# A change to a kernel

A Trainium2 kernel in raw Bass. Each change is traced through the code before it is run; then its result is given, and at the end why.

## The inputs

The reference program's inputs, by name, type and shape:

~~~text
x: float32 [32, 100, 128]
ctx_1024: float32 [32, 1444, 128]
mask_Bx1xSxS2_ik1: int32 [32, 1, 100, 1444]
mask_BxSxS2_ik1: int32 [32, 100, 1444]
mask_B_ik0: int32 [32]
g_xattn: float32 [4]
g_ffn: float32 [4]
L0_xattn_Wq: float32 [128, 128]
L0_xattn_bq: float32 [128]
L0_xattn_Wk: float32 [128, 128]
L0_xattn_bk: float32 [128]
L0_xattn_Wv: float32 [128, 128]
L0_xattn_bv: float32 [128]
L0_xattn_Wo: float32 [128, 128]
L0_xattn_bo: float32 [128]
L0_ffn_router_w: float32 [8, 128]
L0_ffn_rg: float32 [8, 128, 512]
L0_ffn_ru: float32 [8, 128, 512]
L0_ffn_rd: float32 [8, 512, 128]
L0_ffn_sg: float32 [128, 1024]
L0_ffn_su: float32 [128, 1024]
L0_ffn_sd: float32 [1024, 128]
L1_xattn_W_v: float32 [8, 8]
L1_xattn_W_o: float32 [128, 128]
L1_ffn_gw: float32 [128, 32]
L1_ffn_gb: float32 [32]
L1_ffn_w1: float32 [32, 128, 64]
L1_ffn_b1: float32 [32, 64]
L1_ffn_w3: float32 [32, 128, 64]
L1_ffn_b3: float32 [32, 64]
L1_ffn_w2: float32 [32, 64, 128]
L1_ffn_b2: float32 [32, 128]
L1_ffn_sw1: float32 [128, 128]
L1_ffn_sb1: float32 [128]
L1_ffn_sw3: float32 [128, 128]
L1_ffn_sb3: float32 [128]
L1_ffn_sw2: float32 [128, 128]
L1_ffn_sb2: float32 [128]
L2_xattn_Wq: float32 [128, 128]
L2_xattn_bq: float32 [128]
L2_xattn_Wk: float32 [128, 128]
L2_xattn_bk: float32 [128]
L2_xattn_Wv: float32 [128, 128]
L2_xattn_bv: float32 [128]
L2_xattn_ln_gamma: float32 [128]
L2_xattn_ln_beta: float32 [128]
L2_ffn_router_w: float32 [8, 128]
L2_ffn_gate_w: float32 [8, 352, 128]
L2_ffn_up_w: float32 [8, 352, 128]
L2_ffn_down_w: float32 [8, 128, 352]
L3_xattn_Wq: float32 [128, 128]
L3_xattn_Wk: float32 [128, 128]
L3_xattn_Wv: float32 [128, 128]
L3_xattn_Wo: float32 [128, 128]
L3_ffn_W_r: float32 [128, 128]
L3_ffn_W_k: float32 [128, 128]
L3_ffn_W_v: float32 [128, 128]
L3_ffn_mu_r: float32 [128]
L3_ffn_mu_k: float32 [128]
~~~

## The kernel

This version passes the check below. Parts that the changes do not touch are left out, as marked.

~~~python
import numpy as np
from contextlib import ExitStack
import concourse.bass as bass
from concourse import mybir
F32 = mybir.dt.float32
F32R = mybir.dt.float32r
BF16 = mybir.dt.bfloat16
I32 = mybir.dt.int32
ALU = mybir.AluOpType
ACT = mybir.ActivationFunctionType
AX = mybir.AxisListType
B = 32
S = 100
D = 128
KEYS = 1444
HEADS = 16
DK = D // HEADS
GROUPS = 4
HALF = HEADS // 2
KT = -(-KEYS // D)
# ... lines 21 to 24 left out
BLK = 4
TOK = BLK * S
NBLK = B // BLK
# ... lines 28 to 35 left out
def apart(eng, passed):
    eng.sem_inc(passed, 1)
class Memory:
# ... lines 39 to 41 left out
    def sb(self, name, shape, dt=F32):
        return self.ctx.enter_context(self.nc.sbuf_tensor(f"{self.prefix}_{name}", shape, dt))
    def ps(self, name, shape, dt=F32):
        return self.ctx.enter_context(self.nc.psum_tensor(f"{self.prefix}_{name}", shape, dt))
    def sem(self, name):
        self.sems.append(self.nc.alloc_semaphore(f"{self.prefix}_{name}"))
        return self.sems[-1]
# ... lines 49 to 65 left out
def rstd_steps(nc, dve, step, st, mean, rstd, tmp, var_ready, root_ready, eps):
    me, mo, m2e, m2o = st[:, :, 1], st[:, :, 4], st[:, :, 2], st[:, :, 5]
    ve, t, y = tmp[:, 0, :], tmp[:, 1, :], tmp[:, 2, :]
    step(nc.vector.tensor_tensor(t, me, mo, ALU.add))
    step(nc.vector.tensor_scalar(mean, t, 0.5, None, ALU.mult))
    step(nc.vector.tensor_tensor(t, me, mo, ALU.subtract))
    step(nc.vector.scalar_tensor_tensor(t, t, 0.25, t, ALU.mult, ALU.mult))
    step(nc.vector.tensor_tensor(ve, m2e, m2o, ALU.add))
    step(nc.vector.scalar_tensor_tensor(ve, ve, 1.0 / D, t, ALU.mult, ALU.add))
    nc.vector.tensor_scalar(ve, ve, eps, None, ALU.add).then_inc(var_ready, 1)
    dve.wait_ge(root_ready, 1)
    step(nc.vector.reciprocal(y, tmp[:, 3, :]))
    step(nc.vector.tensor_tensor(t, y, y, ALU.mult))
    step(nc.vector.tensor_tensor(t, t, ve, ALU.mult))
    step(nc.vector.tensor_scalar(t, t, -0.5, 1.5, ALU.mult, ALU.add))
    step(nc.vector.tensor_tensor(rstd, y, t, ALU.mult))
def layernorm_transposed(nc, name, x, xnT, ident):
    with ExitStack() as ctx:
        m = Memory(nc, ctx, name)
        st = m.sb("stats", [S, B, 6])
        mean = m.sb("mean", [S, B])
        rstd = m.sb("rstd", [S, B])
        tmp = m.sb("tmp", [S, 4, B])
        xn = m.sb("xn", [S, 2, BLK, D])
        pt = [m.ps(f"pt{i}", [D, TOK]) for i in range(2)]
        dve_step = m.sem("dve_step")
        var_ready = m.sem("var_ready")
        root_ready = m.sem("root_ready")
        xn_ready = m.sem("xn_ready")
        turned = m.sem("turned")
        stored = m.sem("stored")
        block = ctx.enter_context(nc.Block())
        @block.vector
        def _(dve):
            steps = [0]
            def step(ins):
                steps[0] += 1
                ins.then_inc(dve_step, 1)
                dve.wait_ge(dve_step, steps[0])
            with dve.Fori(0, NBLK) as n:
                for j in range(BLK):
                    nc.vector.bn_stats(st[:, n * BLK + j, :], x[:, n * BLK + j, :]).then_inc(dve_step, 1)
            steps[0] += B
            dve.wait_ge(dve_step, steps[0])
            rstd_steps(nc, dve, step, st, mean[:, :], rstd[:, :], tmp, var_ready, root_ready, 1e-5)
            with dve.Fori(0, NBLK // 2) as n:
                for p in range(2):
                    dve.wait_ge(turned, n * 2 * BLK + (p + 1) * BLK)
                    for j in range(BLK):
                        b = (n * 2 + p) * BLK + j
                        nc.vector.tensor_scalar(xn[:, p, j, :], x[:, b, :], mean[:, bass.ds(b, 1)],
                                                rstd[:, bass.ds(b, 1)], ALU.subtract, ALU.mult).then_inc(xn_ready, 1)
        @block.scalar
        def _(act):
            act.wait_ge(var_ready, 1)
            nc.scalar.activation(tmp[:, 3, :], tmp[:, 0, :], ACT.Sqrt).then_inc(root_ready, 1)
            with act.Fori(0, NBLK // 2) as n:
                for p in range(2):
                    act.wait_ge(turned, n * 2 * BLK + (p + 3) * BLK)
                    nc.scalar.activation(xnT[:, bass.ds((n * 2 + p) * TOK, TOK)], pt[p][:, :],
                                         ACT.Copy).then_inc(stored, 1)
        @block.tensor
        def _(pe):
            pe.sem_inc(turned, 2 * BLK)
            pe.sem_inc(stored, 2)
            with pe.Fori(0, NBLK // 2) as n:
                for p in range(2):
                    pe.wait_ge(stored, n * 2 + p + 1)
                    for j in range(BLK):
                        pe.wait_ge(xn_ready, (n * 2 + p) * BLK + j + 1)
                        nc.tensor.transpose(pt[p][:, j * S:(j + 1) * S], xn[:, p, j, :],
                                            ident[0:S, 0:S]).then_inc(turned, 1)
RING = 3
LEAD = 16
def attention_phase(nc, name, x, xnT, ident, w, dram, scale, gate, mask=None, lens=None):
    with ExitStack() as ctx:
        m = Memory(nc, ctx, name)
        sb, ps, sem = m.sb, m.ps, m.sem
# ... lines 144 to 162 left out
        stack = sb("stack", [D, 2, GROUPS, KEYS], F32R)
        v_aug = sb("v_aug", [D, 2, KT, HEADS, 16])
# ... lines 165 to 169 left out
        nmsp = sb("nmsp", [S, 2, 32], F32R)
        nsb = sb("nsb", [D, S])
# ... lines 172 to 177 stand in the diff
        special = mask is not None or lens is not None
        if special:
# ... lines 180 to 200 left out
            loads += [(vl_i[:, :], lens.partition_broadcast(D)), (keyno[:, :], w["keyno"]),
                      (iota_q[:, :], w["iota"].partition_broadcast(S))]
# ... lines 203 to 208 stand in the diff
        ctx_in = [sem(f"ctx_in{i}") for i in range(2)]
        stack_in = [[sem(f"stack_in{i}{h}") for h in range(2)] for i in range(2)]
# ... lines 211 to 213 left out
        ones_ready = sem("ones_ready")
# ... lines 215 to 218 left out
        qneg_ready = sem("qneg_ready")
        pv_done = sem("pv_done")
# ... lines 221 to 226 stand in the diff
            nneg_ready, em_ready = sem("nneg_ready"), sem("em_ready")
        if lens is not None:
# ... lines 229 to 231 left out
        CONSTS = 6 + (1 if lens is not None else 0)
# ... lines 233 to 276 left out
        def p_ring(*job):
            return p_mx[mx_turn[job] % RING]
# ... lines 279 to 297 left out
        def _(sp):
            def stack_load(b, h):
# ... lines 300 to 302 left out
                for g in (2 * h, 2 * h + 1):
                    for part, src in enumerate((khi, klo, khi)):
                        sp.dma_start(stack[32 * part:32 * part + 32, b % 2, g, :].bitcast(F32),
# ... lines 306 to 342 left out
        def _(pool):
# ... lines 344 to 350 stand in the diff
                pool.tensor_tensor(klo[:, :], kf[:, :], khi[:, :].bitcast(F32), ALU.subtract).then_inc(klo_ready, 1)
            def q_low(b):
                pool.wait_ge(qs_ready, b + 1)
                pool.wait_ge(klo_ready, b + 1)
                pool.tensor_tensor(qs[64:96, :, :], qf[64:96, :, :], qs[64:96, :, :].bitcast(F32),
                                   ALU.subtract).then_inc(ql_ready, 1)
# ... lines 357 to 394 left out
            for b in range(B):
# ... lines 396 to 403 left out
                if b + 1 < B:
# ... lines 405 to 412 stand in the diff
                if job == "k0" and b > 0:
# ... lines 414 to 418 left out
                for i, dst in enumerate((kf, khi)):
# ... lines 420 to 422 left out
                    else:
                        ins = act.activation(dst_, src, ACT.Copy)
                ins.then_inc(sc_free, 1)
            def q_round(b):
                taken(act, "q", b)
                wait_some(act, qblk_ready, 2 * b)
                act.activation(qs[:, :, :], qf[:, :, :], ACT.Copy).then_inc(qs_ready, 1)
            def v_evac(job, b):
# ... lines 431 to 436 left out
                for i in range(n):
                    ins = act.activation(v_aug[:, b % 2, o + 4 * i:o + 4 * i + 4, :, 0:DK],
                                         p_slot(job, b)[:, i, :].rearrange("p (t h d) -> p t h d", t=4, h=HEADS),
                                         ACT.Copy)
                ins.then_inc(sc_free, 1)
            def pv_evac(b, h):
# ... lines 443 to 445 left out
                act.activation(osb[:, h, :], p_pv[:, 0:2 * S], ACT.Copy).then_inc(pv_out, 1)
# ... lines 447 to 459 left out
            def pen_make(b):
# ... lines 461 to 465 left out
                act.activation(pen[:, b % 2, :, :], gone[:, b % 2, :, :], ACT.Copy, scale=FAR).then_inc(pen_ready, 1)
            def em_make(b, h):
# ... lines 468 to 471 left out
                act.activation(em[:, b % 2, HALF * h:HALF * h + HALF], nneg[:, h, :], ACT.Exp,
# ... lines 473 to 478 stand in the diff
            pen_make(0)
# ... lines 480 to 508 left out
        def _(dve):
            steps = {"at": 0}
            def step(ins):
# ... lines 512 to 519 stand in the diff
            if mask is not None:
                step(nc.vector.tensor_copy(identb[:, :], ident[:, :]))
# ... lines 522 to 527 stand in the diff
                step(nc.vector.tensor_tensor(kbias[:, :, :], bc(keyno[:, :], 1, B), bc(vl[:, :], 2, KT), ALU.is_ge))
                nc.vector.tensor_scalar(kbias[:, :, :], kbias[:, :, :], -1.0e6, None, ALU.mult).then_inc(consts_ready, 1)
            dve.wait_ge(consts_ready, CONSTS)
# ... lines 531 to 572 left out
            def negate_max(b, h):
# ... lines 574 to 579 left out
                nc.vector.tensor_tensor(nmsp[:, h, HEADS + HALF * h:HEADS + HALF * h + HALF], nm[:, h, :],
                                        hi.bitcast(F32), ALU.subtract).then_inc(negm_ready, 1)
# ... lines 582 to 599 left out
            def normalise(b):
# ... lines 601 to 606 left out
                turned = p_ring("out", b)[0:S, :].rearrange("p (a t c) -> p a t c", a=2, c=32)
# ... lines 608 to 621 left out
                dve.sem_inc(mx_free, 1)
                dve.sem_inc(norm_ready, 1)
# ... lines 624 to 669 left out
            normalise(B - 1)
            concat_copy(B - 1)
# ... lines 672 to 679 stand in the diff
            def slot(*job):
                wait_some(pe, sc_free, sc_turn[job] - 1)
# ... lines 682 to 697 left out
            def q_proj(b):
                to = ring("q", b)
                for g in range(GROUPS):
                    ins = pe.matmul(to[0:96, g * S:(g + 1) * S], wq[:, g, :], xnT[:, b * S:(b + 1) * S],
                                    start=True, stop=True)
                ins.then_inc(mx_full, 1)
            def u_proj(b):
# ... lines 705 to 707 left out
                for t in range(KT):
                    r = D if t < KT - 1 else LAST
                    ins = pe.matmul(to[0:S, 0:HEADS * 9].rearrange("p (h d) -> p h d", h=HEADS),
                                    gone[0:r, b % 2, t, :], v_aug[0:r, b % 2, t, :, 0:9],
# ... lines 712 to 718 left out
            def max_mm(k):
# ... lines 720 to 730 left out
                pe.matmul(to[0:S, 0:n], qblk[0:96, b % 2, HALF * h + head, :], stack[0:96, b % 2, g, o:o + n],
                          start=True, stop=True).then_inc(mx_full, 1)
            def score_mm(b, u):
# ... lines 734 to 740 left out
                for g in range(2):
                    out_ = to[0:r, g, 0:4 * S]
                    ins = pe.matmul(out_, stack[:, b % 2, 2 * h + g, kt * D:kt * D + r],
# ... lines 744 to 749 left out
            def pv_mm(b, u):
# ... lines 751 to 755 left out
                for t in range(4):
                    head = HALF * h + 2 * t
                    ins = pe.matmul(p_pv[32 * t:32 * t + 32, 0:2 * S],
                                    v_aug[0:r, b % 2, kt, head:head + 2, :].rearrange("p h d -> p (h d)"),
# ... lines 760 to 774 left out
            def out_proj(b):
# ... lines 776 to 779 left out
                    ins = pe.matmul(to[0:S, 0:D], ones_row[:, :], bo[:, :], start=False, stop=True)
# ... lines 781 to 786 stand in the diff
            if mask is not None:
# ... lines 788 to 849 left out
def packed_attention_phase(nc, name, x, xnT, ident, w, dram, scale, gate, lens=None):
    with ExitStack() as ctx:
        m = Memory(nc, ctx, name)
        sb, ps, sem = m.sb, m.ps, m.sem
# ... lines 854 to 872 left out
        stack = sb("stack", [D, 2, GROUPS, KEYS], F32R)
        v_aug = sb("v_aug", [D, 2, KT, HEADS, 16])
# ... lines 875 to 881 left out
        nsb = sb("nsb", [D, D])
# ... lines 883 to 888 stand in the diff
        if lens is not None:
# ... lines 890 to 899 left out
                      (iota_q[:, :], w["iota"].partition_broadcast(D))]
# ... lines 901 to 906 stand in the diff
        ctx_in = [sem(f"ctx_in{i}") for i in range(2)]
# ... lines 908 to 911 left out
        ones_ready = sem("ones_ready")
# ... lines 913 to 916 left out
        qneg_ready = sem("qneg_ready")
        pv_done = sem("pv_done")
# ... lines 919 to 924 stand in the diff
        LOADED = 16 * len(loads)
        CONSTS = 8 + (1 if lens is not None else 0)
# ... lines 927 to 980 left out
        def p_ring(*job):
            return p_mx[mx_turn[job] % RING]
# ... lines 983 to 1001 left out
        def _(sp):
            def stack_load(b, h):
# ... lines 1004 to 1006 left out
                for g in (2 * h, 2 * h + 1):
                    for part, src in enumerate((khi, klo, khi)):
                        sp.dma_start(stack[32 * part:32 * part + 32, b % 2, g, :].bitcast(F32),
# ... lines 1010 to 1030 left out
        @block.gpsimd
        def _(pool):
# ... lines 1033 to 1039 stand in the diff
                pool.tensor_tensor(klo[:, :], kf[:, :], khi[:, :].bitcast(F32), ALU.subtract).then_inc(klo_ready, 1)
            def q_low(b):
                pool.wait_ge(qs_ready, b + 1)
                pool.wait_ge(klo_ready, b + 1)
                pool.tensor_tensor(qs[64:96, :, :], qf[64:96, :, :], qs[64:96, :, :].bitcast(F32),
                                   ALU.subtract).then_inc(ql_ready, 1)
# ... lines 1046 to 1082 left out
            for b in range(B):
# ... lines 1084 to 1090 left out
                    q_spread(b + 2, 0)
                if b + 1 < B:
# ... lines 1093 to 1100 stand in the diff
                if job == "k0" and b > 0:
                    act.wait_ge(klo_ready, b)
# ... lines 1103 to 1106 left out
                for i, dst in enumerate((kf, khi)):
# ... lines 1108 to 1110 left out
                    else:
                        ins = act.activation(dst_, src, ACT.Copy)
                ins.then_inc(sc_free, 1)
            def q_round(b):
# ... lines 1115 to 1117 left out
                act.activation(qs[:, :, :], qf[:, :, :], ACT.Copy).then_inc(qs_ready, 1)
            def v_evac(job, b):
# ... lines 1120 to 1123 left out
                for i in range(n):
                    ins = act.activation(v_aug[:, b % 2, o + 4 * i:o + 4 * i + 4, :, 0:DK],
                                         p_slot(job, b)[:, i, :].rearrange("p (t h d) -> p t h d", t=4, h=HEADS),
                                         ACT.Copy)
                ins.then_inc(sc_free, 1)
            def pv_evac(b, h):
# ... lines 1130 to 1132 left out
                act.activation(osb[:, h, :], p_pv[:, 0:2 * S], ACT.Copy).then_inc(pv_out, 1)
            def exps(b, u):
# ... lines 1135 to 1143 left out
                    act.activation(out_, in_, ACT.Exp, bias=kbias[0:rows, b:b + 1, kt], scale=scale).then_inc(sc_free, 1)
                else:
# ... lines 1146 to 1151 stand in the diff
            k_evac("k0", 1)
            k_evac("k12", 1)
# ... lines 1154 to 1173 left out
        def _(dve):
            steps = {"at": 0}
            def step(ins):
# ... lines 1177 to 1184 stand in the diff
            nc.vector.memset(ones_row[:, :], 1.0).then_inc(consts_ready, 1)
            dve.wait_ge(weights_in, LOADED)
# ... lines 1187 to 1192 stand in the diff
                step(nc.vector.tensor_tensor(kbias[:, :, :], bc(keyno[:, :], 1, B), bc(vl[:, :], 2, KT), ALU.is_ge))
                nc.vector.tensor_scalar(kbias[:, :, :], kbias[:, :, :], -1.0e6, None, ALU.mult).then_inc(consts_ready, 1)
            dve.wait_ge(consts_ready, CONSTS)
# ... lines 1196 to 1230 left out
            def negate_max(b, h):
# ... lines 1232 to 1239 left out
                nc.vector.tensor_tensor(nmsp[:, h, HEADS + HALF * h:HEADS + HALF * h + 2 * PACKED + 1], nm[:, h, :],
                                        hi.bitcast(F32), ALU.subtract).then_inc(negm_ready, 1)
# ... lines 1242 to 1255 left out
            def normalise(b):
# ... lines 1257 to 1259 left out
                turned = p_ring("out", b)[0:S, :].rearrange("p (a t c) -> p a t c", a=2, c=32)
# ... lines 1261 to 1268 left out
                dve.sem_inc(mx_free, 1)
                dve.sem_inc(norm_ready, 1)
# ... lines 1271 to 1318 left out
            concat_copy(B - 1)
# ... lines 1320 to 1327 stand in the diff
            def slot(*job):
# ... lines 1329 to 1345 left out
            def q_proj(b):
                to = ring("q", b)
                for g in range(GROUPS):
                    ins = pe.matmul(to[0:96, g * S:(g + 1) * S], wq[:, g, :], xnT[:, b * S:(b + 1) * S],
# ... lines 1350 to 1356 left out
            def max_mm(job):
# ... lines 1358 to 1367 left out
                pe.matmul(to[:, 0:n], qblk[0:96, b % 2, at:at + D], stack[0:96, b % 2, g, o:o + n],
                          start=True, stop=True).then_inc(mx_full, 1)
            def left_mm(job):
# ... lines 1371 to 1379 left out
                for g in range(GROUPS):
                    ins = pe.matmul(to[0:GROUPS * LEFT, 0:n], qleft[:, GROUPS * LEFT * g:GROUPS * LEFT * (g + 1)],
                                    stack[0:96, b % 2, g, o:o + n], start=(g == 0), stop=(g == GROUPS - 1))
                ins.then_inc(mx_full, 1)
            def score_mm(b, u):
# ... lines 1385 to 1389 left out
                for g in range(2):
                    out_ = to[0:r, g, 0:4 * S]
                    at = 4 * S * (2 * h + g)
                    ins = pe.matmul(out_, stack[:, b % 2, 2 * h + g, kt * D:kt * D + r], qblk[:, b % 2, at:at + 4 * S],
                                    start=True, stop=True)
                ins.then_inc(sc_full, 1)
            def pv_mm(b, u):
# ... lines 1397 to 1401 left out
                for t in range(4):
                    head = HALF * h + 2 * t
                    ins = pe.matmul(p_pv[32 * t:32 * t + 32, 0:2 * S],
                                    v_aug[0:r, b % 2, kt, head:head + 2, :].rearrange("p h d -> p (h d)"),
# ... lines 1406 to 1420 left out
            def out_proj(b):
# ... lines 1422 to 1425 left out
                    ins = pe.matmul(to[0:S, 0:D], ones_row[:, :], bo[:, :], start=False, stop=True)
# ... lines 1427 to 1432 stand in the diff
            for g in range(LEAD):
# ... lines 1434 to 1490 left out
def dispatched_ffn_phase(nc, name, x, ident, w, gate, rows_by_slot, rows_by_token):
# ... lines 1492 to 1501 left out
    with ExitStack() as ctx:
        m = Memory(nc, ctx, name)
        sb, ps, sem = m.sb, m.ps, m.sem
# ... lines 1505 to 1509 left out
        before_ = sb("before", [S, S])
        lower = sb("lower", [S, 8, 8])
        st = sb("stats", [S, B, 6])
        mean = sb("mean", [S, B])
        rstd = sb("rstd", [S, B])
        rms = sb("rms", [S, B])
        tmp = sb("tmp", [S, 4, B])
# ... lines 1517 to 1560 left out
        dve_step = sem("dve_step")
        var_ready, root_ready = sem("var_ready"), sem("root_ready")
        xn_ready, copied, turned = sem("xn_ready"), sem("copied"), sem("turned")
# ... lines 1564 to 1678 left out
        def _(pool):
# ... lines 1680 to 1682 left out
            pool.sem_inc(blank_made, 1)
# ... lines 1684 to 1710 left out
        def _(act):
            act.wait_ge(var_ready, 1)
            act.activation(tmp[:, 3, :], tmp[:, 0, :], ACT.Sqrt).then_inc(root_ready, 1)
            act.wait_ge(var_ready, 2)
            act.activation(tmp[:, 3, :], tmp[:, 0, :], ACT.Sqrt).then_inc(root_ready, 1)
            def split_x(mth):
                act.wait_ge(turned, mth + 1)
                if mth < NBLK:
# ... lines 1719 to 1721 left out
                    act.activation(xT[:, mth % 2, :], p_t[:, 0:TOK], ACT.Copy).then_inc(xT_ready, 1)
                elif mth >= NBLK + 2:
                    act.wait_ge(gu_ready, final(mth - 2) + 1)
                act.activation(x_splits(mth)[0], p_t[:, 0:width(mth)], ACT.Copy).then_inc(xh_ready, 1)
            def copy_rows(n):
                act.wait_ge(xn_ready, BLK * (n + 1))
                act.activation(sent[:, BLK * n:BLK * (n + 1), 1, 0:D], sent[:, BLK * n:BLK * (n + 1), 0, 0:D],
                               ACT.Copy).then_inc(copied, 1)
# ... lines 1730 to 1732 left out
            def round_weights(p):
# ... lines 1734 to 1738 left out
                act.activation(wg_hi[:, at:at + PART, :], whole[:, p % 2, 0, :, :], ACT.Copy).then_inc(rounded, 1)
                act.activation(wu_hi[:, at:at + PART, :], whole[:, p % 2, 1, :, :], ACT.Copy).then_inc(rounded, 1)
                act.activation(wd_hi[:, at:at + PART, :], whole[:, p % 2, 2, :, :], ACT.Copy).then_inc(rounded, 1)
            def round_hidden(g):
# ... lines 1743 to 1746 left out
                act.activation(hh[:, g % 2, 0:n], hb[:, g % NH, 0:n], ACT.Copy).then_inc(hh_ready, 1)
            def result(mth):
# ... lines 1749 to 1751 left out
                act.activation(yT[:, 0:width(mth)], p_y[:, 0:width(mth)], ACT.Copy).then_inc(yT_ready, 1)
# ... lines 1753 to 1781 left out
        def _(dve):
            steps = {"at": 0}
            def mark(ins):
                steps["at"] += 1
                ins.then_inc(dve_step, 1)
            def step(ins):
                mark(ins)
                dve.wait_ge(dve_step, steps["at"])
            for b in range(B):
                mark(nc.vector.bn_stats(st[:, b, :], x[:, b, :]))
            dve.wait_ge(dve_step, B)
# ... lines 1793 to 1798 left out
            nc.vector.tensor_scalar(v, t, eps, None, ALU.add).then_inc(var_ready, 1)
            def normalise(n):
                if n == NBLK - 1:
                    dve.wait_ge(inited, 48)
                for j in range(BLK):
                    b = n * BLK + j
                    nc.vector.tensor_scalar(sent[:, b, 0, 0:D], x[:, b, :], mean[:, b:b + 1], rstd[:, b:b + 1],
                                            ALU.subtract, ALU.mult).then_inc(xn_ready, 1)
            normalise(0)
            normalise(1)
            dve.wait_ge(root_ready, 2)
# ... lines 1810 to 1814 left out
            def low_x(mth):
# ... lines 1816 to 1818 left out
                nc.vector.tensor_tensor(lo, src, hi.bitcast(F32), ALU.subtract).then_inc(xl_ready, 1)
            def softmax_start(q):
# ... lines 1821 to 1824 left out
                nc.vector.tensor_tensor(prob[:, :, :], prob[:, :, :], bc(col[:, 0, :], 2, E),
                                        ALU.subtract).then_inc(shifted_ready, 1)
            def choose(q):
# ... lines 1828 to 1842 left out
                dve.wait_ge(dve_step, steps["at"])
# ... lines 1844 to 1860 left out
            def split_weights(p):
                at = part_home(p)
                for k, (low, upper) in enumerate(((wg_lo, wg_hi), (wu_lo, wu_hi), (wd_lo, wd_hi))):
                    dve.wait_ge(rounded, 3 * p + k + 1)
                    nc.vector.tensor_tensor(low[:, at:at + PART, :], whole[:, p % 2, k, :, :],
                                            upper[:, at:at + PART, :].bitcast(F32), ALU.subtract).then_inc(w_split, 1)
# ... lines 1867 to 1872 left out
            def hidden_low(g):
                n = width(group(g))
                dve.wait_ge(hh_ready, g + 1)
                nc.vector.tensor_tensor(hl[:, g % 2, 0:n], hb[:, g % NH, 0:n], hh[:, g % 2, 0:n].bitcast(F32),
                                        ALU.subtract).then_inc(hl_ready, 1)
# ... lines 1878 to 1921 left out
        def _(pe):
            def turn(mth):
# ... lines 1924 to 1927 left out
                if mth < NBLK:
                    for j in range(BLK):
                        pe.wait_ge(xn_ready, BLK * mth + j + 1)
# ... lines 1931 to 1936 left out
                ins.then_inc(turned, 1)
# ... lines 1938 to 2015 left out
def grouped_ffn_phase(nc, name, x, ident, w, gate, scratch):
# ... lines 2017 to 2025 left out
    with ExitStack() as ctx:
        m = Memory(nc, ctx, name)
        sb, ps, sem = m.sb, m.ps, m.sem
# ... lines 2029 to 2037 left out
        st = sb("stats", [S, B, 6])
        mean = sb("mean", [S, B])
        rstd = sb("rstd", [S, B])
        tmp = sb("tmp", [S, 4, B])
        xn = sb("xn", [S, 2, BLK, D])
# ... lines 2043 to 2072 left out
        dve_step = sem("dve_step")
        var_ready, root_ready = sem("var_ready"), sem("root_ready")
        xn_ready, turned = sem("xn_ready"), sem("turned")
# ... lines 2076 to 2224 left out
        def _(dve):
            steps = {"at": 0}
# ... lines 2227 to 2435 left out
def sorted_ffn_phase(nc, name, x, ident, w, gate, rows_by_slot, rows_by_token):
    E = 8
    I = 352
# ... lines 2439 to 2446 left out
    with ExitStack() as ctx:
        m = Memory(nc, ctx, name)
        sb, ps, sem = m.sb, m.ps, m.sem
# ... lines 2450 to 2452 left out
        before_ = sb("before", [S, S])
        lower = sb("lower", [D, E, E])
        rev = sb("rev", [S, E])
        st = sb("stats", [S, B, 6])
        mean, rstd, tmp = sb("mean", [S, B]), sb("rstd", [S, B]), sb("tmp", [S, 4, B])
# ... lines 2458 to 2502 left out
        dve_step = sem("dve_step")
        var_ready, root_ready = sem("var_ready"), sem("root_ready")
        xn_ready, turned, xT_ready, logits_ready = sem("xn_ready"), sem("turned"), sem("xT_ready"), sem("logits_ready")
# ... lines 2506 to 2642 left out
        def _(dve):
            steps = {"at": 0}
# ... lines 2645 to 2711 left out
            def hidden_low(u):
                r = CH[u % NC_][1]
                dve.wait_ge(hh_ready, u + 1)
                nc.vector.tensor_tensor(hl[0:r, u % 2, :], hb[0:r, u % NH, :], hh[0:r, u % 2, :].bitcast(F32),
                                        ALU.subtract).then_inc(hl_ready, 1)
# ... lines 2717 to 2726 left out
            dve.sem_inc(total_ready, 1)
# ... lines 2728 to 2751 left out
        def _(pe):
            def turn_x(n):
                if n > 0:
                    pe.wait_ge(xT_ready, n)
                for j in range(BLK):
                    pe.wait_ge(xn_ready, BLK * n + j + 1)
                    ins = pe.transpose(p_t[:, j * S:(j + 1) * S], sent[:, BLK * n + j, 0:D], ident[0:S, 0:S])
                ins.then_inc(turned, 1)
# ... lines 2760 to 2849 left out
def wide_attention_phase(nc, name, x, xnT, ident, w, dram, gate):
# ... lines 2851 to 2855 left out
    with ExitStack() as ctx:
        m = Memory(nc, ctx, name)
        sb, ps, sem = m.sb, m.ps, m.sem
# ... lines 2859 to 2881 left out
        st = sb("stats", [S, B, 6])
        mean, rstd, tmp = sb("mean", [S, B]), sb("rstd", [S, B]), sb("tmp", [S, 4, B])
# ... lines 2884 to 2895 left out
        turned, turned_out, pv_done, oT_ready = sem("turned"), sem("turned_out"), sem("pv_done"), sem("oT_ready")
        wv_done, con_ready, dve_step = sem("wv_done"), sem("con_ready"), sem("dve_step")
        var_ready, root_ready = sem("var_ready"), sem("root_ready")
# ... lines 2899 to 2952 left out
        def _(act):
# ... lines 2954 to 2959 left out
            def qk_out(b):
# ... lines 2961 to 2966 left out
                act.activation(qbk[:, b % 4:b % 4 + 1], p_q[0:S, 2 * S:2 * S + 1], ACT.Copy).then_inc(qk_ready, 1)
            def exponential(b):
                act.wait_ge(shift_ready, b + 1)
                if b >= 2:
                    act.wait_ge(turned, 3 * (b - 1))
# ... lines 2972 to 2975 left out
            def turned_copy(b, g):
                act.wait_ge(turned, 3 * b + g + 1)
# ... lines 2978 to 2980 left out
                act.activation(probsT[:, g, 0:n], p_t[(3 * b + g) % 2][:, 0:n], ACT.Copy).then_inc(turned_out, 1)
            def root(i):
                act.wait_ge(var_ready, i + 1)
                lo, hi = PARTS[i]
                act.activation(tmp[:, 3, lo:hi], tmp[:, 0, lo:hi], ACT.Sqrt).then_inc(root_ready, 1)
# ... lines 2986 to 3001 left out
        def _(dve):
            steps = {"at": 0}
            def step(ins):
                steps["at"] += 1
                ins.then_inc(dve_step, 1)
                dve.wait_ge(dve_step, steps["at"])
# ... lines 3008 to 3042 left out
            def deviations(i):
# ... lines 3044 to 3052 left out
                nc.vector.tensor_scalar(ve, ve, 1e-5, None, ALU.add).then_inc(var_ready, 1)
            def scales(i):
# ... lines 3055 to 3057 left out
                dve.wait_ge(root_ready, i + 1)
# ... lines 3059 to 3063 left out
            def normalise(b):
                nc.vector.tensor_scalar(con[:, b, :], con[:, b, :], mean[:, b:b + 1], rstd[:, b:b + 1],
                                        ALU.subtract, ALU.mult).then_inc(normed, 1)
# ... lines 3067 to 3106 left out
        def _(pe):
            pe.wait_ge(weights_in, 64)
            def q_proj(b):
                if b > 0:
                    pe.wait_ge(qk_ready, b)
                pe.matmul(p_q[:, 0:S], wq[:, :], xnT[:, b * S:(b + 1) * S], start=True, stop=True).then_inc(q_done, 1)
# ... lines 3113 to 3126 left out
            def turn(b, g):
# ... lines 3128 to 3138 left out
                ins.then_inc(turned, 1)
# ... lines 3140 to 3182 left out
def channel_mix_phase(nc, name, x, xnT, ident, w, gate):
    with ExitStack() as ctx:
        m = Memory(nc, ctx, name)
        sb, ps, sem = m.sb, m.ps, m.sem
# ... lines 3187 to 3201 left out
        v_done, y_ready, turned, x_done, zeroed = sem("v_done"), sem("y_ready"), sem("turned"), sem("x_done"), sem("zeroed")
# ... lines 3203 to 3221 left out
        def _(act):
            act.wait_ge(rest_ready, 1)
            def previous(n):
# ... lines 3225 to 3227 left out
                for i in range(2):
                    act.activation(old[:, par(n), i, :, 1:S], src, ACT.Copy, scale=rest[:, i:i + 1]).then_inc(old_ready, 1)
            def activate(n):
# ... lines 3231 to 3233 left out
                act.activation(gated[:, par(n), :], p_rk[par(n)][0][:, 0:TOK], ACT.Sigmoid).then_inc(gate_ready, 1)
# ... lines 3235 to 3237 left out
                act.activation(pos[:, par(n), :], p_rk[par(n)][1][:, 0:TOK], ACT.Relu).then_inc(pos_ready, 1)
# ... lines 3239 to 3247 left out
        def _(dve):
# ... lines 3249 to 3258 left out
            def product(n):
                dve.wait_ge(gate_ready, num(n) + 1)
                dve.wait_ge(v_done, num(n) + 1)
                if needed(num(n) - 1):
                    dve.wait_ge(turned, num(n) - 1)
                nc.vector.tensor_tensor(y[:, par(n), :], p_v[par(n)][:, 0:TOK], gated[:, par(n), :], ALU.mult).then_inc(y_ready, 1)
            def update_x(n):
                dve.wait_ge(turned, num(n) + 1)
# ... lines 3267 to 3284 left out
        def _(pe):
# ... lines 3286 to 3292 left out
            def value(n):
# ... lines 3294 to 3296 left out
                pe.matmul(p_v[par(n)][:, 0:TOK], wv[:, :], pos[:, par(n), :], start=True, stop=True).then_inc(v_done, 1)
            def turn(n):
# ... lines 3299 to 3303 left out
                ins.then_inc(turned, 1)
# ... lines 3305 to 3337 left out
def store_phase(nc, x, out):
    with ExitStack() as ctx:
        stored = ctx.enter_context(nc.semaphore("x_stored"))
        block = ctx.enter_context(nc.Block())
        @block.sync
        def _(sp):
            sp.dma_start(out, x[:, :, :]).then_inc(stored, 16)
            sp.wait_ge(stored, 16)
def flamingo_kernel(nc, A, out):
    with ExitStack() as ctx:
        x = ctx.enter_context(nc.sbuf_tensor("x_res", [S, B, D], F32))
        ident = ctx.enter_context(nc.sbuf_tensor("ident", [D, D], F32))
        gates = ctx.enter_context(nc.sbuf_tensor("gates", [D, 8], F32))
# ... lines 3351 to 3357 stand in the diff
        rows_by_slot = nc.dram_tensor("rows_by_slot", [8 * CAPACITY, ROW], F32, kind="Internal").ap()
        rows_by_token = nc.dram_tensor("rows_by_token", [2, B * S, D], F32, kind="Internal").ap()
# ... lines 3360 to 3366 stand in the diff
        grouped_ffn_phase(nc, "f1", x, ident, w, gates[0:S, 5:6], scratch)
        with nc.sbuf_tensor("xnT_a2", [D, B * S], F32) as xnT:
            layernorm_transposed(nc, "ln_a2", x, xnT, ident)
            w = {k: A["a2_" + k] for k in ("wq", "wkT", "wv", "bq", "bk", "bv", "gamma", "beta")}
            wide_attention_phase(nc, "a2", x, xnT, ident, w, dram | {"mask2": A["mask2"], "ctxn": A["ctxn"]}, gates[0:S, 2:3])
        rows_by_tile = nc.dram_tensor("rows_by_tile", [EXPERT_TILES * EXPERT_TILE, ROW], F32, kind="Internal").ap()
# ... lines 3373 to 3379 stand in the diff
            layernorm_transposed(nc, "ln_f3", x, xnT, ident)
            w = {k: A["f3_" + k] for k in ("wr", "wk", "wv", "mu")}
            channel_mix_phase(nc, "f3", x, xnT, ident, w, gates[0:S, 7:8])
        store_phase(nc, x, out)
def host_layout(np, inp):
# ... lines 3385 to 3393 left out
    def parts(w):
        return np.stack([np.concatenate([w[:, 32 * g:32 * g + 32]] * 3, axis=1) for g in range(GROUPS)], axis=1)
    L["a0_wq"], L["a0_wk"], L["a0_wv"], L["a0_wo"] = (parts(f["L0_xattn_Wq"].T), f["L0_xattn_Wk"].T,
                                                     f["L0_xattn_Wv"].T, f["L0_xattn_Wo"].T)
    L["a0_bq"] = np.stack([np.tile(f["L0_xattn_bq"][32 * g:32 * g + 32], 3) for g in range(GROUPS)], axis=1)
# ... lines 3399 to 3459 left out
~~~

## The check

Each version is built for the chip and then run in the instruction-level simulator with its race detector on. The run must end, and the outputs must be finite and agree with the reference within bounds. A version can fail by a data race, a semaphore race, a deadlock, NaN or inf, wrong values, a read of memory that it has not written, or a refusal by the build. The simulator fills memory that was never written with NaN and refuses most reads of bytes that still belong to an earlier tile.

## Change 1, to the kernel above

~~~diff
--- before.py
+++ after.py
@@ -172,6 +172,9 @@
         NP = 4
         probs = sb("probs", [D, NP, HALF * S])
         osb = sb("osb", [D, 2, 2 * S])
+        st = sb("stats", [S, B, 6])
+        mean, rstd, tmp = sb("mean", [S, B]), sb("rstd", [S, B]), sb("tmp", [S, 4, B])
+        xn = sb("xn", [S, 2, BLK, D])
         rs = sb("rs", [S, 2, HALF])
         concat = sb("concat", [S, D])
         ctsb = sb("ctsb", [D, S])
@@ -203,6 +206,7 @@
         p_sc = [ps(f"scores{i}", [D, 2, 512]) for i in range(2)]
         p_mx = [ps(f"max{i}", [D, 512]) for i in range(RING)]
         p_pv = ps("pv", [D, 512])
+        p_turn = [p_pv, p_mx[RING - 1]]
         passed = {e: sem("passed_" + e) for e in ("sp", "pool", "act", "dve", "pe")}
         weights_in = sem("weights_in")
         consts_ready = sem("consts_ready")
@@ -221,6 +225,8 @@
         pv_out = sem("pv_out")
         norm_ready = sem("norm_ready")
         dve_step = sem("dve_step")
+        var_ready, root_ready = sem("var_ready"), sem("root_ready")
+        xn_ready, turned, stored = sem("xn_ready"), sem("turned"), sem("stored")
         if mask is not None:
             maskq_in, maskt_in = sem("maskq_in"), sem("maskt_in")
             maskq_ready, gone_ready, pen_ready = sem("maskq_ready"), sem("gone_ready"), sem("pen_ready")
@@ -344,7 +350,12 @@
             pool.memset(ctxT[:, :, KEYS:KT * D], 0.0).then_inc(consts_ready, 1)
             pool.memset(v_aug[:, :, :, :, 8:16], 0.0).then_inc(ones_ready, 1)
             pool.wait_ge(ones_ready, 1)
-            pool.memset(v_aug[:, :, :, :, 8:9], 1.0).then_inc(consts_ready, 1)
+            pool.memset(v_aug[:, :, :, :, 8:9], 1.0).then_inc(ones_ready, 1)
+            for i in range(2):
+                pool.wait_ge(ones_ready, 2 + i)
+                pool.memset(stack[96:128, i, :, :].bitcast(F32), 1.0).then_inc(ones_ready, 1)
+            pool.wait_ge(ones_ready, 4)
+            pool.sem_inc(consts_ready, 3)
             def k_low(b):
                 wait_some(pool, qneg_ready, 2 * b - 2)
                 taken(pool, "k12", b)
@@ -405,8 +416,12 @@
                     neg_spread(b + 1, 0)
         @block.scalar
         def _(act):
+            act.wait_ge(var_ready, 1)
+            act.activation(tmp[:, 3, :], tmp[:, 0, :], ACT.Sqrt).then_inc(root_ready, 1)
+            for n in range(NBLK):
+                act.wait_ge(turned, n + 1)
+                act.activation(xnT[:, n * TOK:(n + 1) * TOK], p_turn[n % 2][:, 0:TOK], ACT.Copy).then_inc(stored, 1)
             act.wait_ge(weights_in, LOADED)
-            act.wait_ge(consts_ready, CONSTS)
             def k_evac(job, b):
                 o, n = (0, 1) if job == "k0" else (CHUNKS[1][0], 2)
                 full(act, job, b)
@@ -473,6 +488,7 @@
                                scale=scale).then_inc(em_ready, 1)
             k_evac("k0", 0)
             k_evac("k12", 0)
+            act.wait_ge(consts_ready, CONSTS)
             q_round(0)
             v_evac("v01", 0)
             v_evac("v2", 0)
@@ -512,8 +528,17 @@
                 steps["at"] += 1
                 ins.then_inc(dve_step, 1)
                 dve.wait_ge(dve_step, steps["at"])
-            nc.vector.memset(stack[96:128, 0, :, :].bitcast(F32), 1.0).then_inc(consts_ready, 1)
-            nc.vector.memset(stack[96:128, 1, :, :].bitcast(F32), 1.0).then_inc(consts_ready, 1)
+            for b in range(B):
+                steps["at"] += 1
+                nc.vector.bn_stats(st[:, b, :], x[:, b, :]).then_inc(dve_step, 1)
+            dve.wait_ge(dve_step, steps["at"])
+            rstd_steps(nc, dve, step, st, mean[:, :], rstd[:, :], tmp, var_ready, root_ready, 1e-5)
+            for b in range(B):
+                n = b // BLK
+                if b % BLK == 0 and n >= 2:
+                    dve.wait_ge(turned, n - 1)
+                nc.vector.tensor_scalar(xn[:, n % 2, b % BLK, :], x[:, b, :], mean[:, b:b + 1], rstd[:, b:b + 1],
+                                        ALU.subtract, ALU.mult).then_inc(xn_ready, 1)
             nc.vector.memset(nmsp[:, :, :].bitcast(F32), 0.0).then_inc(consts_ready, 1)
             nc.vector.memset(ones_row[:, :], 1.0).then_inc(consts_ready, 1)
             dve.wait_ge(weights_in, LOADED)
@@ -522,6 +547,7 @@
             if lens is not None:
                 step(nc.vector.tensor_copy(vl[:, :], vl_i[:, :]))
                 step(nc.vector.tensor_scalar(alive[:, :], vl[:, :], 0.0, None, ALU.is_gt))
+                dve.wait_ge(stored, NBLK)
                 step(nc.vector.tensor_tensor(xnT[:, :].rearrange("p (b s) -> p b s", b=B),
                                              xnT[:, :].rearrange("p (b s) -> p b s", b=B),
                                              bc(alive[:, :], 2, S), ALU.mult))
@@ -672,8 +698,14 @@
             update_x(B - 1)
         @block.tensor
         def _(pe):
+            for n in range(NBLK):
+                if n >= 2:
+                    pe.wait_ge(stored, n - 1)
+                for j in range(BLK):
+                    pe.wait_ge(xn_ready, n * BLK + j + 1)
+                    ins = pe.transpose(p_turn[n % 2][:, j * S:(j + 1) * S], xn[:, n % 2, j, :], ident[0:S, 0:S])
+                ins.then_inc(turned, 1)
             pe.wait_ge(weights_in, LOADED)
-            pe.wait_ge(consts_ready, CONSTS)
             def ring(*job):
                 wait_some(pe, mx_free, mx_turn[job] - RING + 1)
                 return p_ring(*job)
@@ -781,6 +813,8 @@
                 ins.then_inc(mx_full, 1)
             k_proj("k0", 0)
             k_proj("k12", 0)
+            pe.wait_ge(consts_ready, CONSTS)
+            pe.wait_ge(stored, NBLK)
             q_proj(0)
             v_proj("v01", 0)
             v_proj("v2", 0)
@@ -883,6 +917,9 @@
         NP = TOGETHER + 2
         probs = sb("probs", [D, NP, HALF * S])
         osb = sb("osb", [D, 2, 2 * S])
+        st = sb("stats", [S, B, 6])
+        mean, rstd, tmp = sb("mean", [S, B]), sb("rstd", [S, B]), sb("tmp", [S, 4, B])
+        xn = sb("xn", [S, 2, BLK, D])
         rs = sb("rs", [S, 2, HALF])
         concat = sb("concat", [S, D])
         ctsb = sb("ctsb", [D, S])
@@ -901,6 +938,7 @@
         p_sc = [ps(f"scores{i}", [D, 2, 512]) for i in range(2)]
         p_mx = [ps(f"max{i}", [D, 512]) for i in range(RING)]
         p_pv = ps("pv", [D, 512])
+        p_turn = [p_pv, p_mx[RING - 1]]
         passed = {e: sem("passed_" + e) for e in ("sp", "pool", "act", "dve", "pe")}
         weights_in = sem("weights_in")
         consts_ready = sem("consts_ready")
@@ -919,6 +957,8 @@
         pv_out = sem("pv_out")
         norm_ready = sem("norm_ready")
         dve_step = sem("dve_step")
+        var_ready, root_ready = sem("var_ready"), sem("root_ready")
+        xn_ready, turned, stored = sem("xn_ready"), sem("turned"), sem("stored")
         if lens is not None:
             penq_ready = sem("penq_ready")
         block = ctx.enter_context(nc.Block())
@@ -1033,7 +1073,12 @@
             pool.memset(ctxT[:, :, KEYS:KT * D], 0.0).then_inc(consts_ready, 1)
             pool.memset(v_aug[:, :, :, :, 8:16], 0.0).then_inc(ones_ready, 1)
             pool.wait_ge(ones_ready, 1)
-            pool.memset(v_aug[:, :, :, :, 8:9], 1.0).then_inc(consts_ready, 1)
+            pool.memset(v_aug[:, :, :, :, 8:9], 1.0).then_inc(ones_ready, 1)
+            for i in range(2):
+                pool.wait_ge(ones_ready, 2 + i)
+                pool.memset(stack[96:128, i, :, :].bitcast(F32), 1.0).then_inc(ones_ready, 1)
+            pool.wait_ge(ones_ready, 4)
+            pool.sem_inc(consts_ready, 3)
             def k_low(b):
                 wait_some(pool, qneg_ready, 2 * b - 2)
                 taken(pool, "k12", b)
@@ -1093,8 +1138,12 @@
                     neg_spread(b + 1, 0)
         @block.scalar
         def _(act):
+            act.wait_ge(var_ready, 1)
+            act.activation(tmp[:, 3, :], tmp[:, 0, :], ACT.Sqrt).then_inc(root_ready, 1)
+            for n in range(NBLK):
+                act.wait_ge(turned, n + 1)
+                act.activation(xnT[:, n * TOK:(n + 1) * TOK], p_turn[n % 2][:, 0:TOK], ACT.Copy).then_inc(stored, 1)
             act.wait_ge(weights_in, LOADED)
-            act.wait_ge(consts_ready, CONSTS)
             def k_evac(job, b):
                 o, n = (0, 1) if job == "k0" else (CHUNKS[1][0], 2)
                 full(act, job, b)
@@ -1146,6 +1195,7 @@
                     act.activation(out_, in_, ACT.Exp, scale=scale).then_inc(sc_free, 1)
             k_evac("k0", 0)
             k_evac("k12", 0)
+            act.wait_ge(consts_ready, CONSTS)
             q_round(0)
             v_evac("v01", 0)
             v_evac("v2", 0)
@@ -1177,8 +1227,17 @@
                 steps["at"] += 1
                 ins.then_inc(dve_step, 1)
                 dve.wait_ge(dve_step, steps["at"])
-            nc.vector.memset(stack[96:128, 0, :, :].bitcast(F32), 1.0).then_inc(consts_ready, 1)
-            nc.vector.memset(stack[96:128, 1, :, :].bitcast(F32), 1.0).then_inc(consts_ready, 1)
+            for b in range(B):
+                steps["at"] += 1
+                nc.vector.bn_stats(st[:, b, :], x[:, b, :]).then_inc(dve_step, 1)
+            dve.wait_ge(dve_step, steps["at"])
+            rstd_steps(nc, dve, step, st, mean[:, :], rstd[:, :], tmp, var_ready, root_ready, 1e-5)
+            for b in range(B):
+                n = b // BLK
+                if b % BLK == 0 and n >= 2:
+                    dve.wait_ge(turned, n - 1)
+                nc.vector.tensor_scalar(xn[:, n % 2, b % BLK, :], x[:, b, :], mean[:, b:b + 1], rstd[:, b:b + 1],
+                                        ALU.subtract, ALU.mult).then_inc(xn_ready, 1)
             nc.vector.memset(nmsp[:, :, :].bitcast(F32), 0.0).then_inc(consts_ready, 1)
             nc.vector.memset(qleft[:, :].bitcast(F32), 0.0).then_inc(consts_ready, 1)
             nc.vector.memset(mx[:, :, :, :], 0.0).then_inc(consts_ready, 1)
@@ -1187,6 +1246,7 @@
             if lens is not None:
                 step(nc.vector.tensor_copy(vl[:, :], vl_i[:, :]))
                 step(nc.vector.tensor_scalar(alive[:, :], vl[:, :], 0.0, None, ALU.is_gt))
+                dve.wait_ge(stored, NBLK)
                 step(nc.vector.tensor_tensor(xnT[:, :].rearrange("p (b s) -> p b s", b=B),
                                              xnT[:, :].rearrange("p (b s) -> p b s", b=B),
                                              bc(alive[:, :], 2, S), ALU.mult))
@@ -1320,8 +1380,14 @@
             update_x(B - 1)
         @block.tensor
         def _(pe):
+            for n in range(NBLK):
+                if n >= 2:
+                    pe.wait_ge(stored, n - 1)
+                for j in range(BLK):
+                    pe.wait_ge(xn_ready, n * BLK + j + 1)
+                    ins = pe.transpose(p_turn[n % 2][:, j * S:(j + 1) * S], xn[:, n % 2, j, :], ident[0:S, 0:S])
+                ins.then_inc(turned, 1)
             pe.wait_ge(weights_in, LOADED)
-            pe.wait_ge(consts_ready, CONSTS)
             def ring(*job):
                 wait_some(pe, mx_free, mx_turn[job] - RING + 1)
                 return p_ring(*job)
@@ -1427,6 +1493,8 @@
                 ins.then_inc(mx_full, 1)
             k_proj("k0", 0)
             k_proj("k12", 0)
+            pe.wait_ge(consts_ready, CONSTS)
+            pe.wait_ge(stored, NBLK)
             q_proj(0)
             v_proj("v01", 0)
             v_proj("v2", 0)
@@ -3351,7 +3419,6 @@
         setup_phase(nc, A, x, ident, gates)
         dram = {"ctxT": A["ctxT"]}
         with nc.sbuf_tensor("xnT_a0", [D, B * S], F32) as xnT:
-            layernorm_transposed(nc, "ln_a0", x, xnT, ident)
             w = {k: A["a0_" + k] for k in ("wq", "wk", "wv", "wo", "bq", "bk", "bv", "bo")} | {"blk": A["blk"]}
             packed_attention_phase(nc, "a0", x, xnT, ident, w, dram, DK ** -0.5, gates[0:S, 0:1])
         scratch = [nc.dram_tensor(f"weights_by_token{i}", [32, TOK], F32, kind="Internal").ap() for i in range(2)]
@@ -3360,7 +3427,6 @@
         w = {k: A[f"f0_{k}"] for k in ("wg", "wu", "wd", "router")} | {k: A[k] for k in ("before", "lower")}
         dispatched_ffn_phase(nc, "f0", x, ident, w, gates[0:S, 4:5], rows_by_slot, rows_by_token)
         with nc.sbuf_tensor("xnT_a1", [D, B * S], F32) as xnT:
-            layernorm_transposed(nc, "ln_a1", x, xnT, ident)
             w = {k: A["a1_" + k] for k in ("wq", "wk", "wv", "wo")} | {"blk": A["blk"]}
             attention_phase(nc, "a1", x, xnT, ident, w, dram, D ** -0.5, gates[0:S, 1:2], mask=(A["mask1"], A["mask1T"]))
         w = {k: A[f"f1_{k}"] for k in ("wg", "wu", "wd", "router", "bg", "bu", "bd", "bshared", "brouter")}
@@ -3373,7 +3439,6 @@
         w = {k: A[f"f2_{k}"] for k in ("rows", "router")} | {"before": A["before"], "lower": A["lower"], "rev": A["rev8"]}
         sorted_ffn_phase(nc, "f2", x, ident, w, gates[0:S, 6:7], rows_by_tile, rows_by_token)
         with nc.sbuf_tensor("xnT_a3", [D, B * S], F32) as xnT:
-            layernorm_transposed(nc, "ln_a3", x, xnT, ident)
             w = {k: A["a3_" + k] for k in ("wq", "wk", "wv", "wo")} | {k: A[k] for k in ("blk", "keyno", "iota")}
             packed_attention_phase(nc, "a3", x, xnT, ident, w, dram, DK ** -0.5, gates[0:S, 3:4], lens=A["lens"])
         with nc.sbuf_tensor("xnT_f3", [D, B * S], F32) as xnT:
~~~

### Trace

1. The hunks, in order.
- `attention_phase` gains SBUF `st`, `mean`, `rstd`, `tmp`, `xn`. PSUM gets only an alias, `p_turn = [p_pv, p_mx[RING - 1]]`. Five semaphores are new.
- Pool takes over the two `stack[96:128]` memsets and ends with `sem_inc(consts_ready, 3)`.
- ACT gets the Sqrt and eight copies to `xnT`; its `consts_ready` wait moves below the first two `k_evac` calls.
- DVE loses the stack memsets, and gains 32 `bn_stats`, `rstd_steps` and 32 `tensor_scalar`. The lens branch waits `stored`.
- PE gains 8 x 4 transposes; its `consts_ready` wait moves below `k_proj`, joined by `stored`.
- `packed_attention_phase` gets the same hunks. Three `layernorm_transposed` calls go (a0, a1, a3); a2 and f3 keep theirs.

2. Does `consts_ready` still reach its constant? In `attention_phase`, ctxT memset 1, Pool's `sem_inc` 3, `nmsp` 1, `ones_row` 1: six, and CONSTS is 6 without lens (a1 passes only a mask). In the packed phase, 1 + 3 + `nmsp`, `qleft`, `mx`, `ones_row` = 8, plus 1 from `kbias` with lens. Both agree. The moved waits ask for the full total, so no mixture of increments can satisfy them early.

3. Does the `sem_inc` stand for finished memsets? A sequencer increment does not imply completion, so the wait before it matters. Trip by trip: the 8:16 memset gives `ones_ready` 1; wait 1; the 8:9 memset gives 2; i=0 waits 2 and gives 3; i=1 waits 3 and gives 4; `pool.wait_ge(ones_ready, 4)` precedes the `sem_inc`. All three are landed, across Q7 cores too. In `stack` Pool writes only partitions 96 to 127. `stack_load` writes `32 * part` for part 0 to 2, so 0 to 95: no overlap with a DMA that starts early. Row 96 onwards is read by `score_mm`, after PE's `consts_ready` wait.

4. DVE statistics. 32 increments of `dve_step`, `steps["at"]` = 32, wait 32 before any read of `st`. `rstd_steps` goes through `step`, which continues from 33. `ve` plus eps increments `var_ready`; ACT waits 1, reads `tmp[:, 0, :]`, writes `tmp[:, 3, :]`, increments `root_ready`; DVE waits 1 before `reciprocal`. The later read of `ve` is ordered through ACT. The last step waits for `rstd`, so the per-partition scalars are not read stale. Shapes match: `st` is [100,32,6], `mean` and `rstd` [100,32], `tmp` [100,4,32].

5. The `xn` ring. Blocks 0 and 1 fill halves 0 and 1. At b=8, n=2 waits `turned` >= 1; at n=4 it waits 3; at n=7 it waits 6, which is block 5, the last user of half 1. `turned` sits on the fourth transpose only, and MATMULs complete in program order (the Trainium skill, "TensorE: Matmul & The Clock Gate"), so the other three are finished. PE's wait is `n * BLK + j + 1`: 1 for the first, 32 for the last; DVE makes 32 increments.

6. PSUM during the transposes. Could PE overwrite a bank ACT is reading? n=2 writes `p_pv` after `stored` >= 1, block 0's copy; n=3 writes `p_mx[2]` after 2; n=7 after 6, block 5. Adjacent blocks use different banks. Four outputs of 100 columns fill 0:400 of a 512-column bank. Input is 100 partitions against `ident[0:S, 0:S]`, output 128 partitions, fp32: the removed phase's shapes. Total PSUM remains 4 + 3 + 1 = 8 banks, since `p_turn` adds none.

7. Does the main pipeline enter an aliased bank too soon? `k_proj` is paired with `k_evac`, which increments `sc_free`, so it uses `p_sc`. The first ring user is `q_proj(0)`, standing after `pe.wait_ge(stored, NBLK)`: all eight copies have finished. `pv_mm` comes later still. Bits left by the transposes in `p_pv` are no worse than those left by an earlier batch element; its start flags are on omitted lines.

8. Deadlock by walking the engines. DVE block n needs PE block n-2; PE block n needs ACT copy n-2; ACT copy n needs PE block n: always backwards. ACT's first wait, `var_ready`, needs only DVE. PE then runs `k_proj` k0 and k12 on two slots, and ACT evacuates them without constants. DVE's memsets come after the `xn` loop and need nobody. With lens, DVE waits `stored` 8 before its `kbias` increment, while ACT has already done all eight copies before any wait for constants. No cycle.

9. Readers and writers of `xnT`. ACT writes all 8 x 400 = 3200 columns. In the lens case DVE multiplies in place after `dve.wait_ge(stored, NBLK)`, and the `kbias` increment follows a completed `step`; PE's `q_proj` waits for CONSTS, so it sees the multiplied values. Without lens PE's `stored` wait covers it.

10. What did the earlier constant waits protect in `k_proj` and `k_evac`? The counted constants are the ctxT padding, `v_aug` columns 8:16, stack rows 96 up, `nmsp`, `ones_row`, `qleft`, `mx` and `kbias`. Only the padding from column 1444 could touch K. `klo`, `khi` and `stack` feed KEYS columns, so the K chunks presumably stop at 1444, but `k_proj`'s body and CHUNKS are left out. `v_evac` and its projection are after the wait on both engines.

11. Names. `turned = p_ring("out", b)...` is local to `normalise`, so it does not disturb the semaphore used at DVE level. `n` and `b` in the loops are shadowed by parameters or local names in the visible helpers. The new semaphores come from `m.sem`, hence enter the same list as the others.

12. `x` is read by DVE early and rewritten by DVE in `update_x`. Those writes come after results that passed PE's waits on `xn_ready`, so the reads are over.

13. Space. The new buffers add 768 + 128 + 128 + 512 + 4096 = 5632 bytes per partition, now coexisting with the attention buffers. The visible ones are large (stack 46208, `v_aug` 24576, probs 12800 in a1), and the masked phase adds more on omitted lines. The total cannot be formed; this is an open risk.

14. Weighing. No ordering fault was found. The riskiest new access is the reuse of `p_mx[2]` and `p_pv` as transpose outputs, closed by `pe.wait_ge(stored, NBLK)` before `q_proj(0)`. Remaining doubts are SBUF space first, at build, then the hidden width of `k_proj`. The forecast is a pass.

Verdict before the run: it passes the check (chance of passing: 85 in 100).

### Result

The version passed the check. It also gave the right result on a Trainium2 chip.

## Why change 1 passed

A near version failed with a data race:

~~~text
RaceCondition: Serialization hazard (Pool instruction with Q7 core 6 writing SBUF partitions 96-111 then Pool instruction with Q7 core 0 writing SBUF partitions 96-111): the earlier instruction is Pool instruction #7 and engine Pool is only synchronized with Pool instructions through #6 when the current instruction issues; two Q7 cores both reading, or both writing, the same 16 SBUF partitions at the same time can corrupt data and hang the Pool engine (seen on trn2 hardware). Make the Pool engine wait for the earlier instruction's completion before it issues the current one.
Earlier instruction:
[cut]
~~~

From that version to this one:

~~~diff
--- before.py
+++ after.py
@@ -351,7 +351,10 @@
             pool.memset(v_aug[:, :, :, :, 8:16], 0.0).then_inc(ones_ready, 1)
             pool.wait_ge(ones_ready, 1)
-            pool.memset(v_aug[:, :, :, :, 8:9], 1.0).then_inc(consts_ready, 1)
+            pool.memset(v_aug[:, :, :, :, 8:9], 1.0).then_inc(ones_ready, 1)
             for i in range(2):
-                pool.memset(stack[96:128, i, :, :].bitcast(F32), 1.0).then_inc(consts_ready, 1)
+                pool.wait_ge(ones_ready, 2 + i)
+                pool.memset(stack[96:128, i, :, :].bitcast(F32), 1.0).then_inc(ones_ready, 1)
+            pool.wait_ge(ones_ready, 4)
+            pool.sem_inc(consts_ready, 3)
             def k_low(b):
                 wait_some(pool, qneg_ready, 2 * b - 2)
@@ -1071,7 +1074,10 @@
             pool.memset(v_aug[:, :, :, :, 8:16], 0.0).then_inc(ones_ready, 1)
             pool.wait_ge(ones_ready, 1)
-            pool.memset(v_aug[:, :, :, :, 8:9], 1.0).then_inc(consts_ready, 1)
+            pool.memset(v_aug[:, :, :, :, 8:9], 1.0).then_inc(ones_ready, 1)
             for i in range(2):
-                pool.memset(stack[96:128, i, :, :].bitcast(F32), 1.0).then_inc(consts_ready, 1)
+                pool.wait_ge(ones_ready, 2 + i)
+                pool.memset(stack[96:128, i, :, :].bitcast(F32), 1.0).then_inc(ones_ready, 1)
+            pool.wait_ge(ones_ready, 4)
+            pool.sem_inc(consts_ready, 3)
             def k_low(b):
                 wait_some(pool, qneg_ready, 2 * b - 2)
~~~

The easiest place to break was Pool's new run of memsets. The operand `stack[96:128, i, :, :]` starts at partition 96, and the Q7 cores are counted from an operand's start partition (settled fact, matching the message). So cores 0 and 1 serve partitions 96-127 there, while in `v_aug[:, :, :, :, 8:9]`, which starts at 0, core 6 serves 96-111. Two different cores would write the same 16 partitions.

In the near version the `v_aug` 8:9 memset incremented `consts_ready`, and the stack memsets followed with no wait. Its message names core 6 then core 0 on partitions 96-111, with Pool synchronized only through #6. The earlier instruction #7 is likely that `v_aug` memset, as the instruction text is cut.

The line that keeps this version right is `pool.wait_ge(ones_ready, 2 + i)`: i=0 waits 2, after the 8:9 memset; i=1 waits 3, after the first stack memset. Then `pool.wait_ge(ones_ready, 4)` makes `pool.sem_inc(consts_ready, 3)` stand for completed memsets. The rule comes from the message; the skill's GPSIMD page adds that consecutive Pool instructions are no barrier between cores.

In the kernel before the change, DVE made the stack memsets, so this Pool pair did not exist.

The trace in hindsight. The forecast was right. No single step decided it; step 3 comes nearest, with the correct `ones_ready` count (1, 2, 3, 4), but it uses the waits only to show that the `sem_inc` follows landed memsets. "across Q7 cores too" touches completion, not the hazard of core 6 and core 0 on partitions 96-111. Step 14 ranks the PSUM alias riskiest instead.

Step 6's claim that adjacent blocks use different banks is true, and its counts hold; step 13's sum, 768 + 128 + 128 + 512 + 4096 = 5632, also holds. 

Steps 7, 10 and 13 rested on left-out lines: start flags, the `k_proj` width, the space total. The pass settles space in the build, and the other two for the simulator; the chip run gave the right result.

To carry over. When memsets move onto Pool, compare the start partitions of neighbouring Pool operands: where different Q7 cores, counted from each start, touch the same 16 partitions, look for a wait on the earlier instruction's completion.
